# DLRM forward pass: embedding lookups, pairwise dot products and a top MLP

A Trainium2 kernel in raw Bass, and a series of changes to it. Each change is traced through the code, then its result is given.

The kernel handles 2048 samples as 16 tiles in four blocks. For each tile Pool gathers 16 embedding rows per sample into `rows` by indirect DMA, and the tensor engine transposes them in groups through three short PSUM banks; the other ten features are looked up per block by multiplying one-hot columns with table chunks that are split into a high and a low float32r part. ACT and DVE copy turned groups, looked-up vectors and dense features into `combined`, from which `dot_tile` forms all pairwise dots, and these travel through a DRAM scratch into `pairs` for a three-layer MLP. The low part of each table is written over the bytes of its `whole_table`. Every engine runs its own static program, and counting semaphores such as `half_done`, `turned_done`, `dots_done` and `gathered` order all reuse of buffers and banks.

## The inputs

The reference program's inputs, by name, type and shape:

~~~text
r_dense_features: float32 [2048, 128]
ids: int32 [2048, 26]
tbl_0: float32 [1250, 128]
tbl_1: float32 [1000, 128]
tbl_2: float32 [1250, 128]
tbl_3: float32 [12500, 128]
tbl_4: float32 [1250, 128]
tbl_5: float32 [1000, 128]
tbl_6: float32 [125000, 128]
tbl_7: float32 [1000, 128]
tbl_8: float32 [1250, 128]
tbl_9: float32 [1000, 128]
tbl_10: float32 [12500, 128]
tbl_11: float32 [1250, 128]
tbl_12: float32 [1250, 128]
tbl_13: float32 [1250, 128]
tbl_14: float32 [1250, 128]
tbl_15: float32 [1250, 128]
tbl_16: float32 [1250, 128]
tbl_17: float32 [1000, 128]
tbl_18: float32 [1250, 128]
tbl_19: float32 [1250, 128]
tbl_20: float32 [1000, 128]
tbl_21: float32 [1250, 128]
tbl_22: float32 [1000, 128]
tbl_23: float32 [12500, 128]
tbl_24: float32 [1000, 128]
tbl_25: float32 [1000, 128]
W_top1: float32 [607, 512]
b_top1: float32 [512]
W_top2: float32 [512, 256]
b_top2: float32 [256]
W_top3: float32 [256, 1]
~~~

## The kernel

This version passes the check below.

~~~python
from contextlib import ExitStack
import numpy as np
import concourse.bass as bass
from concourse import mybir
F32, F32R, I32 = mybir.dt.float32, mybir.dt.float32r, mybir.dt.int32
ALU = mybir.AluOpType
RELU, ABS = mybir.ActivationFunctionType.Relu, mybir.ActivationFunctionType.Abs
P = 128
BATCH, D, FEATURES = 2048, 128, 26
TILES = BATCH // P
PER_BLOCK = 4
BLOCKS = TILES // PER_BLOCK
LAST = BLOCKS - 1
COLS = PER_BLOCK * P
PER_HALF = 2
HALF_COLS = PER_HALF * P
VECTORS = FEATURES + 1
REACH = (VECTORS - 1) // 2
PAIRS = VECTORS * REACH
H1, H2 = 512, 256
LAYER1, LAYER2 = H1 // P, H2 // P
TABLE_ROWS = [1250, 1000, 1250, 12500, 1250, 1000, 125000, 1000, 1250, 1000, 12500, 1250, 1250, 1250, 1250, 1250, 1250,
              1000, 1250, 1250, 1000, 1250, 1000, 12500, 1000, 1000]
SLOT_FEATURES = [6, 3, 10, 23, 2, 4, 8, 11, 12, 13, 14, 15, 16, 18, 19, 21, 0, 1, 5, 7, 9, 17, 20, 22, 24, 25]
SLOT_VECTORS = [0] + [f + 1 for f in SLOT_FEATURES]
GATHERED = [16, 16, 16, 16]
MOST_GATHERED = max(GATHERED)
IN_BLOCK = [FEATURES - n for n in GATHERED]
BLOCK_OF = [m for m in range(BLOCKS) for _ in range(IN_BLOCK[m])]
LOOKS = len(BLOCK_OF)
FIRST_LOOK = [sum(IN_BLOCK[:m]) for m in range(BLOCKS + 1)]
LOOK_FEATURE = [SLOT_FEATURES[GATHERED[m] + s - FIRST_LOOK[m]] for s, m in enumerate(BLOCK_OF)]
ROWS_K = 125
ROWS_SPRAY = ROWS_K - ROWS_K % 16
CHUNKS = [TABLE_ROWS[f] // ROWS_K for f in LOOK_FEATURE]
TABLE_PLACES = 4
HOT_PLACES = 20
ID_PLACES = 3
LOOK_PLACES = 15
SPLIT_AHEAD = 2
HIGH, LOW = range(2)
GROUPS = [[4, 4, 4, 4] for _ in range(BLOCKS)]
IN_QUAD = 4
QUADS = P // IN_QUAD
AT_ONCE = 2
SQUARE = AT_ONCE * VECTORS
HALF_P = P // AT_ONCE
SPAN = P // IN_QUAD
LOADED = VECTORS + SPAN
PER_BANK = 8
FILLS = QUADS // PER_BANK
WRAPPED = VECTORS + REACH
F_PER_K = P // REACH
K_PAIRS = F_PER_K * REACH
K_TILES = 1 + PAIRS // K_PAIRS
PAIR_SLICES = K_TILES - 1
STORES = 2 * IN_QUAD
PAIR_LOADS = PAIR_SLICES * IN_QUAD
WEIGHT_LOADS = 7
SHORT_BANKS, LOOK_BANKS, OUT_BANKS = 3, 2, 2
ROW_COLS = {8: 0, 10: 16}
UNITS = [(m, 0, COLS) for m in range(LAST)] + [(LAST, 0, HALF_COLS), (LAST, HALF_COLS, HALF_COLS + P),
                                               (LAST, HALF_COLS + P, COLS)]
STORED = [(t, PER_HALF) for t in range(0, TILES - PER_HALF, PER_HALF)] + [(TILES - 2, 1), (TILES - 1, 1)]
OUTS = LAYER1 + LAYER2 + 1
FIRST, SECOND, THIRD = range(LAYER1), range(LAYER1, LAYER1 + LAYER2), LAYER1 + LAYER2
HALVES_AFTER = [[6, 5, 5, 4] for _ in range(LAST)]
OUTS_AFTER = [4, 6, 7, 7]
FIRST_MOVES = [8, 8, 8, 8]
PART_PAIRS = [(HIGH, HIGH), (HIGH, LOW), (LOW, HIGH)]
SPLIT_WEIGHTS = 2
SPLIT_BESIDE = 2
ACT_HOTS = [1, 2, 4, 5, 7, 8]
LOOKS_BEFORE_TURN = 4
def group_slots(t, g):
    sizes = GROUPS[t // PER_BLOCK]
    first = sum(sizes[:g])
    return range(first, first + sizes[g])
def n_groups(t):
    return len(GROUPS[t // PER_BLOCK])
def groups_by(t):
    return sum(n_groups(i) for i in range(t + 1))
def evens_by(t):
    return sum((n_groups(i) + 1) // 2 for i in range(t + 1))
def odds_by(t):
    return sum(n_groups(i) // 2 for i in range(t + 1))
def turn_use(t, g):
    return groups_by(t - 1) + t * FILLS + g
def fill_use(t, b):
    return groups_by(t) + t * FILLS + b
def gathered_by(t, g):
    return sum(len(group_slots(i, g)) for i in range(t % 2, t + 1, 2) if g < n_groups(i))
def halves(s):
    c = CHUNKS[s]
    return [range(c // 2), range(c // 2, c)]
def chunks_before(s):
    return sum(CHUNKS[:s])
HALF_ENDS = [chunks_before(s) + part[-1] + 1 for s in range(LOOKS) for part in halves(s)]
def runs_of(s, h):
    part = halves(s)[h]
    place, n = (chunks_before(s) + part[0]) % HOT_PLACES, len(part)
    first = min(n, HOT_PLACES - place)
    return [run for run in ((part[0], first, place), (part[0] + first, n - first, 0)) if run[1]]
def by_act(half):
    s, h = divmod(half, 2)
    return h == 1 and s in ACT_HOTS
def hots_by_act(half):
    return sum(by_act(i) for i in range(half + 1))
def hots_by_dve(half):
    return half + 1 - hots_by_act(half)
def free_places(half):
    if HALF_ENDS[half] <= HOT_PLACES:
        return 0
    last_read = HALF_ENDS[half] - 1 - HOT_PLACES
    return 1 + next(i for i, end in enumerate(HALF_ENDS) if last_read < end)
def look_steps(half):
    s, h = divmod(half, 2)
    part = list(halves(s)[h])
    return [("look", s, part[:2]), ("look", s, part[2:])]
def out_steps(v):
    return ([("product", v, i, k) for i in FIRST for k in range(K_TILES)]
            + [("product", v, i, k) for i in SECOND for k in range(LAYER1)] + [("third", v)])
def matmuls(step):
    return 2 * len(step[2]) if step[0] == "look" else 2
def merge(looks, outs, spread):
    at = [(spread * (i + 0.5) / len(looks), 0, i) for i in range(len(looks))]
    at += [((i + 0.5) / len(outs), 1, i) for i in range(len(outs))]
    return [(looks, outs)[which][i] for _, which, i in sorted(at)]
def work_after(t):
    m, u = divmod(t, PER_BLOCK)
    if m == LAST:
        half, one, two = out_steps(LAST), out_steps(LAST + 1), out_steps(LAST + 2)
        return [out_steps(LAST - 1)[:12], out_steps(LAST - 1)[12:-1], [],
                half[4:-1] + one[:2] + half[-1:] + one[2:-1] + two[:2] + one[-1:] + two[2:]][u]
    first = 2 * FIRST_LOOK[m + 1] + sum(HALVES_AFTER[m][:u])
    looks = [step for half in range(first, first + HALVES_AFTER[m][u]) for step in look_steps(half)]
    outs = out_steps(m - 1)[sum(OUTS_AFTER[:u]):sum(OUTS_AFTER[:u + 1])] if m > 0 else []
    if u == 0:
        return looks[:2 * SPLIT_BESIDE] + merge(looks[2 * SPLIT_BESIDE:], outs, 1.0)
    return merge(looks, outs, 0.8 if u == PER_BLOCK - 1 else 1.0)
def steps_after(t):
    ahead = [("turn", t + 1, g) for g in range(n_groups(t + 1))] if t + 1 < TILES else []
    m, u = divmod(t, PER_BLOCK)
    if m > 1 and u == 0:
        ahead = out_steps(m - 2)[-1:] + ahead
    if t == TILES - 2:
        ahead = ahead[:-1] + out_steps(LAST - 1)[-1:] + out_steps(LAST)[:4] + ahead[-1:]
    return ahead + work_after(t)
STEPS = [steps_after(t) for t in range(TILES)]
START = [step for half in range(2 * IN_BLOCK[0]) for step in look_steps(half)]
START[4 * LOOKS_BEFORE_TURN:4 * LOOKS_BEFORE_TURN] = [("turn", 0, g) for g in range(n_groups(0))]
def done_in(steps):
    ends = []
    for step in steps:
        if step[0] == "turn":
            ends.append(step)
        elif step[0] == "look" and step[2][-1] == CHUNKS[step[1]] - 1:
            ends.append(("look", step[1]))
        elif step[0] == "third":
            ends.append(("out", step[1], THIRD))
        elif step[0] == "product" and step[3] == (K_TILES if step[2] in FIRST else LAYER1) - 1:
            ends.append(("out", step[1], step[2]))
    return ends
ENDS = [done_in(steps) for steps in STEPS]
def looks_in(t):
    return [end[1] for end in ENDS[t] if end[0] == "look"]
def moves_by(t):
    return sum(len(move_parts(tile)) for tile in range(t + 1))
def move_parts(t):
    m, u = divmod(t, PER_BLOCK)
    wrap = -FIRST_LOOK[m] % LOOK_PLACES
    parts = [(0, FIRST_MOVES[m]), (FIRST_MOVES[m], IN_BLOCK[m])] if u == 0 else [(0, IN_BLOCK[m])]
    cut = []
    for a, b in parts:
        cut += [(a, wrap), (wrap, b)] if a < wrap < b else [(a, b)]
    return cut
def out_number(v, i):
    return v * OUTS + i
def part_of(t):
    h = next(h for h, (first, tiles) in enumerate(STORED) if first <= t < first + tiles)
    return h, t - STORED[h][0]
def unit_parts(v):
    return [h for h, (first, _) in enumerate(STORED) if unit_of(first)[0] == v]
def unit_of(t):
    m, u = divmod(t, PER_BLOCK)
    v = next(v for v, (of, a, b) in enumerate(UNITS) if of == m and a <= u * P < b)
    return v, u - UNITS[v][1] // P
def unit_tiles(v):
    return (UNITS[v][2] - UNITS[v][1]) // P
def pair_rows():
    at = {}
    for a in range(VECTORS):
        for b in range(a + 1, VECTORS):
            at[a, b] = D + len(at)
    rows = []
    for f in range(VECTORS):
        for k in range(1, REACH + 1):
            pair = SLOT_VECTORS[f], SLOT_VECTORS[(f + k) % VECTORS]
            rows.append(at[min(pair), max(pair)])
    return rows
def build(nc, dense, ids, ids_by_feature, tables, W1, b1, W2, b2, W3, y):
    with ExitStack() as ctx:
        def sb(name, shape, dt=F32):
            return ctx.enter_context(nc.sbuf_tensor(name, shape, dt))
        def sem(name):
            return ctx.enter_context(nc.semaphore(name))
        def bank(name):
            return ctx.enter_context(nc.psum_tensor(name, [P, 512], F32))
        all_ids = sb("all_ids", [P, TILES, MOST_GATHERED], I32)
        spread_ids = sb("spread_ids", [P, ID_PLACES, COLS], I32)
        rows = sb("rows", [P, 2, MOST_GATHERED, D])
        whole_table, low_table, high_table = [], [], []
        for i in range(TABLE_PLACES):
            shape = [P, max(CHUNKS[s] for s in range(i, LOOKS, TABLE_PLACES)), D]
            with nc.sbuf_tensor(f"whole_table{i}", shape, F32) as whole:
                pass
            whole_table.append(whole)
            low_table.append(sb(f"low_table{i}", shape, F32R))
            high_table.append(sb(f"high_table{i}", shape, F32R))
        table_parts = [high_table, low_table]
        one_hot = sb("one_hot", [P, HOT_PLACES, COLS], F32R)
        chunk_row = {c: sb(f"chunk_row{c}", [P, c]) for c in sorted(set(CHUNKS))}
        identity = sb("identity", [P, P])
        ones = sb("ones", [P, 1])
        first_use = sb("first_use", [P, 1])
        looked_up = sb("looked_up", [P, LOOK_PLACES, COLS])
        all_combined = sb("all_combined", [P, P * VECTORS + LOADED - SQUARE])
        combined = all_combined[:, 0:P * VECTORS].rearrange("d (p v) -> d p v", v=VECTORS)
        all_dots = sb("all_dots", [P, SQUARE * PER_HALF * QUADS])
        with nc.sbuf_tensor("dense_cols", [P, 2, COLS], F32) as dense_cols:
            pass
        low_dense = sb("low_dense", [P, 2, COLS], F32R)
        high_dense = sb("high_dense", [P, COLS], F32R)
        with nc.sbuf_tensor("pairs", [P, PAIR_SLICES, COLS], F32) as pairs:
            pass
        low_pairs = sb("low_pairs", [P, PAIR_SLICES, COLS], F32R)
        high_pairs = sb("high_pairs", [P, PAIR_SLICES, COLS], F32R)
        with nc.sbuf_tensor("w1_again", [P, H1], F32) as w1_again:
            pass
        hidden1 = sb("hidden1", [P, LAYER1, COLS])
        hidden2 = sb("hidden2", [P, LAYER2, PER_BLOCK, P])
        with nc.sbuf_tensor("w1", [P, K_TILES, H1], F32) as w1:
            pass
        low_w1 = sb("low_w1", [P, K_TILES, H1], F32R)
        high_w1 = sb("high_w1", [P, K_TILES, H1], F32R)
        w1_parts = [high_w1, low_w1]
        pairs_parts = [high_pairs, low_pairs]
        w2 = sb("w2", [P, LAYER1, H2])
        w3 = sb("w3", [P, LAYER2])
        bias1 = sb("bias1", [P, LAYER1])
        bias2 = sb("bias2", [P, LAYER2])
        y_sb = sb("y_sb", [P, TILES])
        block_scratch = [nc.dram_tensor(f"block_scratch{i}", (P, WRAPPED, PER_HALF * QUADS), F32).ap() for i in range(2)]
        last_scratch = [nc.dram_tensor(f"last_scratch{i}", (P, WRAPPED, STORED[2 * LAST + i][1] * QUADS), F32).ap()
                        for i in range(len(STORED) - 2 * LAST)]
        short_bank = [bank(f"short_bank{i}") for i in range(SHORT_BANKS)]
        row_bank = bank("row_bank")
        look_bank = [bank(f"look_bank{i}") for i in range(LOOK_BANKS)]
        out_bank = [bank(f"out_bank{i}") for i in range(OUT_BANKS)]
        ids_loaded = sem("ids_loaded")
        spread_loaded = [sem(f"spread_loaded{i}") for i in range(ID_PLACES)]
        table_loaded = [sem(f"table_loaded{i}") for i in range(TABLE_PLACES)]
        table_high = sem("table_high")
        table_split = sem("table_split")
        weights_loaded = sem("weights_loaded")
        weights_folded = sem("weights_folded")
        weights_high = sem("weights_high")
        weights_split = sem("weights_split")
        weights_whole = sem("weights_whole")
        inputs_high = sem("inputs_high")
        inputs_split = sem("inputs_split")
        identity_cleared = sem("identity_cleared")
        constants_ready = sem("constants_ready")
        row_bank_ready = sem("row_bank_ready")
        gathered = [[sem(f"gathered{i}_{g}") for g in range(max(len(of) for of in GROUPS))] for i in range(2)]
        dense_loaded = [sem(f"dense_loaded{i}") for i in range(2)]
        one_hot_ready = sem("one_hot_ready")
        act_distances = sem("act_distances")
        act_hot_ready = sem("act_hot_ready")
        ones_ready = sem("ones_ready")
        half_done = sem("half_done")
        look_copied = sem("look_copied")
        look_moved = sem("look_moved")
        turned_done = sem("turned_done")
        even_copied = sem("even_copied")
        odd_copied = sem("odd_copied")
        dense_copied = sem("dense_copied")
        dots_done = sem("dots_done")
        dots_copied = sem("dots_copied")
        out_done = sem("out_done")
        out_copied = sem("out_copied")
        late_copied = sem("late_copied")
        scratch_stored = [sem(f"scratch_stored{i}") for i in range(5)]
        pairs_loaded = [sem(f"pairs_loaded{i}") for i in range(4)]
        y_stored = sem("y_stored")
        block = ctx.enter_context(nc.Block())
        ids_by_tile = ids.rearrange("(p t) f -> p t f", t=TILES)
        def fill_bank(t, b):
            return short_bank[fill_use(t, b) % SHORT_BANKS]
        def turn_bank(t, g):
            return short_bank[turn_use(t, g) % SHORT_BANKS]
        def bank_row(c):
            return row_bank[:, ROW_COLS[c]:ROW_COLS[c] + c]
        def group_views(t, g):
            slots = group_slots(t, g)
            return (combined[:, :, 1 + slots[0]:2 + slots[-1]],
                    turn_bank(t, g)[:, 0:len(slots) * P].rearrange("d (s p) -> d p s", s=len(slots)))
        def landed(t, g):
            return gathered[t % 2][g], 16 * gathered_by(t, g)
        def part_stored(h):
            if h < 2 * LAST:
                return scratch_stored[h % 2], STORES * 16 * (h // 2 + 1)
            return scratch_stored[2 + h - 2 * LAST], STORES * 16
        def loaded(v):
            return pairs_loaded[max(0, v - LAST + 1)], PAIR_LOADS * len(unit_parts(v)) * 16 * (v + 1 if v < LAST else 1)
        def copied(n):
            return (out_copied, n + 1) if n < LAST * OUTS else (late_copied, n + 1 - LAST * OUTS)
        def dots_of(h):
            first, tiles = STORED[h]
            at = first % PER_HALF * SQUARE * QUADS
            return all_dots[:, at:at + SQUARE * tiles * QUADS].rearrange("p (c q) -> p c q", c=SQUARE)
        def weight_parts(w):
            return w[:, 0, :], w[0:K_PAIRS, 1:K_TILES, :]
        def input_views(m):
            return [(dense_cols[:, m % 2, :], high_dense[:], low_dense[:, m % 2, :]),
                    (pairs[0:K_PAIRS], high_pairs[0:K_PAIRS], low_pairs[0:K_PAIRS])]
        def scratch_of(h):
            return block_scratch[h % 2] if h < 2 * LAST else last_scratch[h - 2 * LAST]
        def store_dots(h, j):
            to, of = scratch_of(h)[j * SPAN:(j + 1) * SPAN], dots_of(h)
            row, c = j // AT_ONCE * HALF_P + j % AT_ONCE * VECTORS, j % AT_ONCE * VECTORS
            return [(to[:, 1:VECTORS, :], of[row:row + SPAN, c + 1:c + VECTORS, :]),
                    (to[:, VECTORS:WRAPPED, :], of[row:row + SPAN, c:c + REACH, :])]
        def load_pairs(v, h, k, j):
            first, tiles = STORED[h]
            u = first - UNITS[v][0] * PER_BLOCK - UNITS[v][1] // P
            to = pairs[0:K_PAIRS, k, UNITS[v][1]:UNITS[v][2]].rearrange("p (j q) -> p j q", j=IN_QUAD)
            step = WRAPPED + 1
            at = step * F_PER_K * k + 1
            of = scratch_of(h)[j * SPAN:(j + 1) * SPAN].rearrange("f g q -> (f g) q")[at:at + step * F_PER_K]
            of = of.rearrange("(f k) q -> f k q", k=step)[:, 0:REACH]
            return to[:, j, u * QUADS:(u + tiles) * QUADS], of
        def bias_and_place(v, i):
            m, a, b = UNITS[v]
            of = out_bank[out_number(v, i) % OUT_BANKS]
            if i in FIRST:
                return bias1[:, i:i + 1], hidden1[:, i, a:b], of[:, 0:b - a]
            o = i - LAYER1
            return (bias2[:, o:o + 1],
                    hidden2[:, o, a // P:b // P, :].rearrange("h u (i j) -> h j u i", j=IN_QUAD),
                    of[:, 0:b - a].rearrange("h (j u i) -> h j u i", j=IN_QUAD, u=unit_tiles(v)))
        def result_and_place(v):
            m, a, b = UNITS[v]
            return (y_sb[:, m * PER_BLOCK + a // P:m * PER_BLOCK + b // P],
                    out_bank[out_number(v, THIRD) % OUT_BANKS][:, a // P:b // P])
        @block.sync
        def _(sp):
            def load_dense(m):
                if m > 1:
                    sp.wait_ge(out_done, out_number(m - 2, LAYER1))
                    sp.wait_ge(dense_copied, (m - 1) * PER_BLOCK)
                sp.dma_start(dense_cols[:, m % 2, :], dense[:, m * COLS:(m + 1) * COLS]).then_inc(dense_loaded[m % 2], 16)
            def load_ids(s):
                i = s % ID_PLACES
                sp.dma_start(spread_ids[:, i, :], ids_by_feature[s:s + 1, :].to_broadcast([P, COLS])).then_inc(
                    spread_loaded[i], 16)
            def load_table(s):
                i = s % TABLE_PLACES
                t = tables[LOOK_FEATURE[s]].rearrange("(p c) d -> p c d", c=CHUNKS[s])
                for a, b in ((0, ROWS_SPRAY), (ROWS_SPRAY, ROWS_K)):
                    sp.dma_start(whole_table[i][a:b, 0:CHUNKS[s], :], t[a:b]).then_inc(table_loaded[i], 16)
            def load_ahead(s):
                if s + ID_PLACES < LOOKS:
                    sp.wait_ge(one_hot_ready, hots_by_dve(2 * s + 1))
                    if by_act(2 * s + 1):
                        sp.wait_ge(act_hot_ready, hots_by_act(2 * s + 1))
                    load_ids(s + ID_PLACES)
                if s + TABLE_PLACES < LOOKS:
                    sp.wait_ge(half_done, 2 * (s + 1))
                    load_table(s + TABLE_PLACES)
            def load_weights():
                sp.dma_start(w1[:, 0, :], W1[0:D, :]).then_inc(weights_loaded, 16)
                sp.dma_start(w1_again[:], W1[D + PAIRS:D + PAIRS + D, :]).then_inc(weights_loaded, 16)
                sp.dma_start(w1[0:K_PAIRS, 1:K_TILES, :],
                             W1[D:D + PAIRS, :].rearrange("(k p) n -> p k n", p=K_PAIRS)).then_inc(weights_loaded, 16)
                sp.dma_start(w2[:], W2.rearrange("(k p) n -> p k n", p=P)).then_inc(weights_loaded, 16)
                with nc.allow_non_contiguous_dma(reason="a few hundred words of biases, once"):
                    sp.dma_start(w3[:], W3.rearrange("(k p) o -> p (k o)", p=P)).then_inc(weights_loaded, 16)
                    sp.dma_start(bias1[:], b1.rearrange("(k p) -> p k", p=P)).then_inc(weights_loaded, 16)
                    sp.dma_start(bias2[:], b2.rearrange("(k p) -> p k", p=P)).then_inc(weights_loaded, 16)
            def store_part(h, samples):
                sp.wait_ge(dots_copied, sum(STORED[h]) * FILLS)
                if h > 1 and h % 2 == 0 and h < 2 * LAST:
                    sp.wait_ge(*loaded(h // 2 - 1))
                for j in samples:
                    for to, of in store_dots(h, j):
                        sp.dma_start(to, of).then_inc(part_stored(h)[0], 16)
            def load_part(h, samples):
                v = unit_of(STORED[h][0])[0]
                sp.wait_ge(*part_stored(h))
                if v > 0:
                    sp.wait_ge(out_done, out_number(UNITS[v][0] - 1, LAYER1))
                for j in samples:
                    for k in range(PAIR_SLICES):
                        to, of = load_pairs(v, h, k, j)
                        sp.dma_start(to, of).then_inc(loaded(v)[0], 16)
            sp.dma_start(all_ids[:], ids_by_tile).then_inc(ids_loaded, 16)
            for s in range(ID_PLACES):
                load_ids(s)
                load_table(s)
            for s in range(ID_PLACES, TABLE_PLACES):
                load_table(s)
            load_dense(0)
            load_dense(1)
            for s in range(IN_BLOCK[0]):
                load_ahead(s)
            for t in range(TILES):
                m, u = divmod(t, PER_BLOCK)
                looks = looks_in(t)
                last = t == TILES - 1
                ends = [h for h, part in enumerate(STORED) if t + 1 == sum(part)]
                for h in ends:
                    store_part(h, range(IN_QUAD // 2) if last else range(IN_QUAD))
                for h in ends:
                    if h % 2 == 1 or h >= 2 * LAST:
                        load_part(h, range(IN_QUAD // 2) if last else range(IN_QUAD))
                for s in looks:
                    load_ahead(s)
                if u == PER_BLOCK - 2 and m < LAST:
                    load_part(2 * m, range(IN_QUAD))
                if t == 0:
                    load_weights()
                if u == PER_BLOCK - 2 and m > 0 and m + 1 < BLOCKS:
                    load_dense(m + 1)
            sp.wait_ge(*copied(LAST * OUTS - 1))
            sp.wait_ge(*copied(len(UNITS) * OUTS - 1))
            sp.dma_start(y.rearrange("(p t) o -> p (t o)", t=TILES), y_sb[:]).then_inc(y_stored, 16)
            sp.wait_ge(y_stored, 16)
        @block.gpsimd
        def _(pool):
            def gather(t):
                for g in range(n_groups(t)):
                    for slot in group_slots(t, g):
                        nc.gpsimd.indirect_dma_start(
                            rows[:, t % 2, slot, :], None, tables[SLOT_FEATURES[slot]][:, :],
                            bass.IndirectOffsetOnAxis(ap=all_ids[:, t, slot:slot + 1], axis=0)).then_inc(gathered[t % 2][g], 16)
            nc.gpsimd.memset(ones[:], 1.0).then_inc(ones_ready, 1)
            nc.gpsimd.memset(identity[:], 0.0).then_inc(identity_cleared, 1)
            nc.gpsimd.memset(all_combined[:, P * VECTORS:], 0.0).then_inc(constants_ready, 1)
            for c in chunk_row:
                nc.gpsimd.iota(chunk_row[c][:], pattern=[[1, c]], base=0, channel_multiplier=c,
                               allow_small_or_imprecise_dtypes=True).then_inc(constants_ready, 1)
            pool.wait_ge(identity_cleared, 1)
            nc.gpsimd.affine_select(out=identity[:], in_=identity[:], compare_op=ALU.not_equal, fill=1.0, base=0,
                                    pattern=[[-1, P]], channel_multiplier=1).then_inc(constants_ready, 1)
            pool.wait_ge(ids_loaded, 16)
            gather(0)
            gather(1)
            for t in range(TILES - 2):
                pool.wait_ge(turned_done, groups_by(t))
                gather(t + 2)
        @block.tensor
        def _(pe):
            def look_up(s, chunks):
                c_all = CHUNKS[s]
                if chunks[0] == 0:
                    if s >= LOOK_BANKS:
                        pe.wait_ge(look_copied, s - LOOK_BANKS + 1)
                    pe.wait_ge(table_split, s + 1)
                h = int(chunks[0] >= c_all // 2)
                if by_act(2 * s + h):
                    pe.wait_ge(act_hot_ready, hots_by_act(2 * s + h))
                else:
                    pe.wait_ge(one_hot_ready, hots_by_dve(2 * s + h))
                for c in chunks:
                    for part in (HIGH, LOW):
                        last = nc.tensor.matmul(look_bank[s % LOOK_BANKS][:], table_parts[part][s % TABLE_PLACES][0:ROWS_K, c, :],
                                                one_hot[0:ROWS_K, (chunks_before(s) + c) % HOT_PLACES, :],
                                                start=(c == 0 and part == HIGH), stop=(c == c_all - 1 and part == LOW))
                if chunks[-1] in (c_all // 2 - 1, c_all - 1):
                    last.then_inc(half_done, 1)
            def out_use(v, i):
                return out_bank[out_number(v, i) % OUT_BANKS]
            def wait_for_bank(v, i):
                if out_number(v, i) >= OUT_BANKS:
                    pe.wait_ge(*copied(out_number(v, i) - OUT_BANKS))
            def product(v, i, k):
                m, a, b = UNITS[v]
                if k == 0:
                    wait_for_bank(v, i)
                out = out_use(v, i)[:, 0:b - a]
                if i in FIRST:
                    rows_k, last_k = (P if k == 0 else K_PAIRS), K_TILES - 1
                    if m < LAST:
                        if i == 0 and k == 0:
                            pe.wait_ge(weights_split, 1)
                            pe.wait_ge(inputs_split, m + 1)
                        of_parts = ([high_dense[:], low_dense[:, m % 2, :]] if k == 0 else
                                    [of[0:K_PAIRS, k - 1, :] for of in pairs_parts])
                        for weight, of in PART_PAIRS:
                            last = nc.tensor.matmul(out, w1_parts[weight][0:rows_k, k, i * P:(i + 1) * P], of_parts[of],
                                                    start=(k == 0 and weight == of), stop=(k == last_k and weight == LOW))
                    else:
                        if i == 0 and k == 0:
                            pe.wait_ge(weights_whole, 1)
                            pe.wait_ge(dense_loaded[m % 2], (m // 2 + 1) * 16)
                        if i == 0 and k == 1:
                            pe.wait_ge(*loaded(v))
                        of = dense_cols[:, m % 2, a:b] if k == 0 else pairs[0:K_PAIRS, k - 1, a:b]
                        last = nc.tensor.matmul(out, w1[0:rows_k, k, i * P:(i + 1) * P], of, start=(k == 0), stop=(k == last_k))
                else:
                    o, last_k = i - LAYER1, LAYER1 - 1
                    pe.wait_ge(*copied(out_number(v, k)))
                    last = nc.tensor.matmul(out, w2[:, k, o * P:(o + 1) * P], hidden1[:, k, a:b], start=(k == 0),
                                            stop=(k == last_k))
                if k == last_k:
                    last.then_inc(out_done, 1)
            def third(v):
                m, a, b = UNITS[v]
                wait_for_bank(v, THIRD)
                pe.wait_ge(*copied(out_number(v, THIRD) - 1))
                for u in range(a // P, b // P):
                    for k in range(LAYER2):
                        last = nc.tensor.matmul(out_use(v, THIRD)[:, u:u + 1], hidden2[:, k, u, :], w3[:, k:k + 1],
                                                start=(k == 0), stop=(k == LAYER2 - 1))
                last.then_inc(out_done, 1)
            def wait_for_use(n):
                before = n - SHORT_BANKS
                if before < 0:
                    return
                t = next(t for t in range(TILES) if before < fill_use(t, FILLS))
                if before >= fill_use(t, 0):
                    pe.wait_ge(dots_copied, t * FILLS + before - fill_use(t, 0) + 1)
                elif (before - turn_use(t, 0)) % 2 == 0:
                    pe.wait_ge(even_copied, evens_by(t - 1) + (before - turn_use(t, 0)) // 2 + 1)
                else:
                    pe.wait_ge(odd_copied, odds_by(t - 1) + (before - turn_use(t, 0)) // 2 + 1)
            def turn_group(t, g):
                wait_for_use(turn_use(t, g))
                if t == 0 and g == 0:
                    pe.wait_ge(constants_ready, 2 + len(chunk_row))
                pe.wait_ge(*landed(t, g))
                for q, slot in enumerate(group_slots(t, g)):
                    last = nc.tensor.transpose(turn_bank(t, g)[:, q * P:(q + 1) * P], rows[:, t % 2, slot, :], identity[:])
                last.then_inc(turned_done, 1)
            def dot_tile(t):
                pe.wait_ge(even_copied, evens_by(t))
                pe.wait_ge(odd_copied, odds_by(t))
                pe.wait_ge(dense_copied, t + 1)
                pe.wait_ge(look_moved, moves_by(t))
                for b in range(FILLS):
                    wait_for_use(fill_use(t, b))
                    for q in range(PER_BANK):
                        for j in range(0, IN_QUAD, AT_ONCE):
                            at = ((b * PER_BANK + q) * IN_QUAD + j) * VECTORS
                            row = j // AT_ONCE * HALF_P
                            last = nc.tensor.matmul(fill_bank(t, b)[row:row + LOADED, q * SQUARE:(q + 1) * SQUARE],
                                                    all_combined[:, at:at + LOADED], all_combined[:, at:at + SQUARE],
                                                    start=True, stop=True)
                    last.then_inc(dots_done, 1)
            def work(steps):
                for kind, *of in steps:
                    if kind == "look":
                        look_up(*of)
                    elif kind == "product":
                        product(*of)
                    elif kind == "third":
                        third(*of)
                    else:
                        turn_group(*of)
            work(START)
            for t in range(TILES):
                dot_tile(t)
                work(STEPS[t])
        @block.scalar
        def _(act):
            def high_part(s):
                if s >= LOOKS:
                    return
                i, c = s % TABLE_PLACES, CHUNKS[s]
                if s >= TABLE_PLACES:
                    act.wait_ge(half_done, 2 * (s - TABLE_PLACES + 1))
                act.wait_ge(table_loaded[i], (s // TABLE_PLACES + 1) * 32)
                nc.scalar.copy(high_table[i][0:ROWS_K, 0:c, :], whole_table[i][0:ROWS_K, 0:c, :]).then_inc(table_high, 1)
            def make_half(half):
                s, h = divmod(half, 2)
                act.wait_ge(spread_loaded[s % ID_PLACES], (s // ID_PLACES + 1) * 16)
                if free_places(half):
                    act.wait_ge(half_done, free_places(half))
                for c in halves(s)[h]:
                    row = chunk_row[CHUNKS[s]][:, c:c + 1]
                    last = nc.scalar.activation(one_hot[:, (chunks_before(s) + c) % HOT_PLACES, :],
                                                spread_ids[:, s % ID_PLACES, :], ABS, bias=row, scale=-1.0)
                last.then_inc(act_distances, 1)
                act.wait_ge(act_distances, hots_by_act(half))
                for c, n, place in runs_of(s, h):
                    hots = one_hot[:, place:place + n, :]
                    last = nc.scalar.activation(hots, hots, RELU, bias=ones[:, 0:1], scale=-1.0)
                last.then_inc(act_hot_ready, 1)
            def copy_look(s):
                if s >= LOOK_PLACES:
                    act.wait_ge(look_moved, moves_by(BLOCK_OF[s - LOOK_PLACES] * PER_BLOCK + PER_BLOCK - 1))
                act.wait_ge(half_done, 2 * (s + 1))
                nc.scalar.copy(looked_up[:, s % LOOK_PLACES, :], look_bank[s % LOOK_BANKS][:]).then_inc(look_copied, 1)
            def wait_for_tile(t):
                if t > 0:
                    act.wait_ge(dots_done, t * FILLS)
            def move_looks(t, first, last):
                m, u = divmod(t, PER_BLOCK)
                for a, b in move_parts(t):
                    if u == 0 and not first <= a < last:
                        continue
                    s = FIRST_LOOK[m] + a
                    act.wait_ge(look_copied, FIRST_LOOK[m] + b)
                    wait_for_tile(t)
                    place = s % LOOK_PLACES
                    nc.scalar.copy(combined[:, :, 1 + GATHERED[m] + a:1 + GATHERED[m] + b],
                                   looked_up[:, place:place + b - a, u * P:(u + 1) * P].rearrange("d n p -> d p n")).then_inc(
                                       look_moved, 1)
            def copy_dense(t):
                m, u = divmod(t, PER_BLOCK)
                v, place = unit_of(t)
                _, a, b = UNITS[v]
                act.wait_ge(dense_loaded[m % 2], (m // 2 + 1) * 16)
                wait_for_tile(t)
                nc.scalar.copy(
                    combined[:, :, 0].rearrange("d (i j) -> d j i", j=IN_QUAD),
                    dense_cols[:, m % 2, a:b].rearrange("d (j u i) -> d u j i", j=IN_QUAD, u=unit_tiles(v))[:, place]).then_inc(
                        dense_copied, 1)
            def copy_group(t, g):
                act.wait_ge(turned_done, groups_by(t - 1) + g + 1)
                wait_for_tile(t)
                to, of = group_views(t, g)
                nc.scalar.copy(to, of).then_inc(odd_copied, 1)
            def copy_dots(t, b):
                h, place = part_of(t)
                if h > 0 and place == 0 and b == 0:
                    act.wait_ge(*part_stored(min(h - 1, 2 * LAST)))
                act.wait_ge(dots_done, t * FILLS + b + 1)
                at = place * QUADS + b * PER_BANK
                nc.scalar.copy(dots_of(h)[:, :, at:at + PER_BANK],
                               fill_bank(t, b)[:, 0:PER_BANK * SQUARE].rearrange("p (q c) -> p c q", q=PER_BANK)).then_inc(
                                   dots_copied, 1)
            def copy_out(v, i):
                if (v, i) == (0, 0):
                    act.wait_ge(weights_loaded, WEIGHT_LOADS * 16)
                act.wait_ge(out_done, out_number(v, i) + 1)
                if i == THIRD:
                    to, of = result_and_place(v)
                    nc.scalar.copy(to, of).then_inc(out_copied, 1)
                else:
                    bias, to, of = bias_and_place(v, i)
                    nc.scalar.activation(to, of, RELU, bias=bias).then_inc(out_copied, 1)
            def high_weights():
                act.wait_ge(weights_folded, 1)
                for to, of in zip(weight_parts(high_w1), weight_parts(w1)):
                    last = nc.scalar.copy(to, of)
                last.then_inc(weights_high, 1)
            def high_inputs(m):
                act.wait_ge(*loaded(m))
                for whole, high, _ in input_views(m):
                    last = nc.scalar.copy(high, whole)
                last.then_inc(inputs_high, 1)
            def copy_ends(ends):
                for kind, *of in ends:
                    if kind == "turn":
                        t, g = of
                        if g == 0 and t > PER_BLOCK and t % PER_BLOCK == 1:
                            high_inputs(t // PER_BLOCK - 1)
                        if g == 0 and t > 0:
                            move_looks(t, 0, FIRST_MOVES[t // PER_BLOCK])
                        if g % 2 == 1:
                            copy_group(t, g)
                    elif kind == "look":
                        s, = of
                        copy_look(s)
                        m = BLOCK_OF[s]
                        if s == FIRST_MOVES[0] - 1:
                            move_looks(0, 0, FIRST_MOVES[0])
                        if s == FIRST_LOOK[m + 1] - 1:
                            move_looks(m * PER_BLOCK, FIRST_MOVES[m], IN_BLOCK[m])
                        high_part(s + SPLIT_AHEAD)
                        if s + SPLIT_AHEAD in ACT_HOTS[1:]:
                            make_half(2 * (s + SPLIT_AHEAD) + 1)
                    elif of[0] < LAST:
                        copy_out(*of)
            act.wait_ge(ones_ready, 1)
            nc.scalar.activation(first_use[:], ones[:], ABS)
            high_part(0)
            act.wait_ge(constants_ready, 2 + len(chunk_row))
            high_part(1)
            make_half(2 * ACT_HOTS[0] + 1)
            start = done_in(START)
            copy_ends(start[:LOOKS_BEFORE_TURN])
            copy_dense(0)
            copy_ends(start[LOOKS_BEFORE_TURN:])
            for t in range(TILES):
                for b in range(FILLS):
                    copy_dots(t, b)
                if t + 1 < TILES:
                    copy_dense(t + 1)
                    copy_ends(ENDS[t])
                if t == SPLIT_WEIGHTS:
                    high_weights()
            v, h = len(UNITS) - 1, len(STORED) - 1
            act.wait_ge(dots_copied, TILES * FILLS)
            for j in range(IN_QUAD // 2, IN_QUAD):
                for to, of in store_dots(h, j):
                    nc.scalar.dma_start(to, of).then_inc(part_stored(h)[0], 16)
            act.wait_ge(*part_stored(h))
            act.wait_ge(out_done, out_number(LAST - 1, LAYER1))
            for j in range(IN_QUAD // 2, IN_QUAD):
                for k in range(PAIR_SLICES):
                    to, of = load_pairs(v, h, k, j)
                    nc.scalar.dma_start(to, of).then_inc(loaded(v)[0], 16)
        @block.vector
        def _(dve):
            def split_table(s):
                i, c = s % TABLE_PLACES, CHUNKS[s]
                dve.wait_ge(table_high, s + 1)
                nc.vector.tensor_tensor(low_table[i][0:ROWS_K, 0:c, :], whole_table[i][0:ROWS_K, 0:c, :],
                                        high_table[i][0:ROWS_K, 0:c, :], ALU.subtract).then_inc(table_split, 1)
            def make_half(half):
                s, h = divmod(half, 2)
                if h == 0:
                    dve.wait_ge(spread_loaded[s % ID_PLACES], (s // ID_PLACES + 1) * 16)
                if free_places(half):
                    dve.wait_ge(half_done, free_places(half))
                for c, n, place in runs_of(s, h):
                    last = nc.vector.tensor_tensor(
                        one_hot[:, place:place + n, :], spread_ids[:, s % ID_PLACES:s % ID_PLACES + 1, :].to_broadcast([P, n, COLS]),
                        bank_row(CHUNKS[s])[:, c:c + n].unsqueeze(2).to_broadcast([P, n, COLS]), ALU.is_equal)
                last.then_inc(one_hot_ready, 1)
                if h == 1 or by_act(half + 1):
                    split_table(s)
            def copy_group(t, g):
                dve.wait_ge(turned_done, groups_by(t - 1) + g + 1)
                if t > 0:
                    dve.wait_ge(dots_done, t * FILLS)
                to, of = group_views(t, g)
                nc.vector.tensor_copy(to, of).then_inc(even_copied, 1)
            def copy_out(v, i):
                dve.wait_ge(out_done, out_number(v, i) + 1)
                if i == THIRD:
                    to, of = result_and_place(v)
                    nc.vector.tensor_copy(to, of).then_inc(late_copied, 1)
                else:
                    bias, to, of = bias_and_place(v, i)
                    nc.vector.tensor_scalar(to, of, bias, 0.0, ALU.add, ALU.max).then_inc(late_copied, 1)
            def fold_weights():
                dve.wait_ge(weights_loaded, WEIGHT_LOADS * 16)
                nc.vector.tensor_tensor(w1[:, 0, :], w1[:, 0, :], w1_again[:], ALU.add).then_inc(weights_folded, 1)
            def low_weights():
                dve.wait_ge(weights_high, 1)
                for to, of, high in zip(weight_parts(low_w1), weight_parts(w1), weight_parts(high_w1)):
                    last = nc.vector.tensor_tensor(to, of, high, ALU.subtract)
                last.then_inc(weights_split, 1)
            def whole_weights():
                dve.wait_ge(out_done, out_number(LAST - 1, LAYER1))
                for to, low, high in zip(weight_parts(w1), weight_parts(low_w1), weight_parts(high_w1)):
                    last = nc.vector.tensor_tensor(to, high, low, ALU.add)
                last.then_inc(weights_whole, 1)
            def low_inputs(m):
                dve.wait_ge(inputs_high, m + 1)
                for whole, high, low in input_views(m):
                    last = nc.vector.tensor_tensor(low, whole, high, ALU.subtract)
                last.then_inc(inputs_split, 1)
            def make(made, count):
                for half in range(made, min(made + count, 2 * LOOKS)):
                    if not by_act(half):
                        make_half(half)
                return min(made + count, 2 * LOOKS)
            dve.wait_ge(constants_ready, 2 + len(chunk_row))
            for c, row in chunk_row.items():
                nc.vector.tensor_copy(bank_row(c), row[:]).then_inc(row_bank_ready, 1)
            dve.wait_ge(row_bank_ready, len(chunk_row))
            made = make(0, 2 * LOOKS_BEFORE_TURN + 2)
            for g in range(0, n_groups(0), 2):
                copy_group(0, g)
            made = make(made, 2 * IN_BLOCK[0] - made + 4)
            for t in range(LAST * PER_BLOCK):
                for g in range(0, n_groups(t + 1), 2):
                    copy_group(t + 1, g)
                if t > 0 and t % PER_BLOCK == 0:
                    low_inputs(t // PER_BLOCK - 1)
                made = make(made, HALVES_AFTER[t // PER_BLOCK][t % PER_BLOCK])
                if t == SPLIT_WEIGHTS - 1:
                    fold_weights()
                if t == SPLIT_WEIGHTS:
                    low_weights()
            for t in range(LAST * PER_BLOCK, TILES):
                if t + 1 < TILES:
                    for g in range(0, n_groups(t + 1), 2):
                        copy_group(t + 1, g)
                if t == LAST * PER_BLOCK:
                    low_inputs(LAST - 1)
                if t == TILES - 3:
                    whole_weights()
                for kind, *of in ENDS[t]:
                    if kind == "out" and of[0] >= LAST:
                        copy_out(*of)
_INS = (['r_dense_features', 'ids'] + [f'tbl_{i}' for i in range(FEATURES)]
        + ['W_top1', 'b_top1', 'W_top2', 'b_top2', 'W_top3'])
def kernel(**inputs):
    import concourse.bacc as bacc
    from concourse.bass_utils import run_bass_kernel_spmd as run
    nc = bacc.Bacc("TRN2", target_bir_lowering=False, num_devices=1)
    order = list(range(D)) + pair_rows() + list(range(D + PAIRS, D + PAIRS + D))
    arrays, args = {}, {}
    for name in _INS:
        a = np.asarray(inputs[name])
        if name == 'W_top1':
            a = a[np.array(order)]
        if name == 'ids':
            a = a[:, SLOT_FEATURES[:MOST_GATHERED]]
        if name == 'r_dense_features':
            a = a.reshape(QUADS, IN_QUAD, TILES, D)
            columns = []
            for m, first, last in UNITS:
                t = a[:, :, m * PER_BLOCK + first // P:m * PER_BLOCK + last // P, :]
                columns.append(t.transpose(3, 1, 2, 0).reshape(D, last - first))
            a = np.concatenate(columns, axis=1)
        a = np.ascontiguousarray(a)
        arrays["in_" + name] = a
        args[name] = nc.dram_tensor("in_" + name, a.shape, mybir.dt.from_np(a.dtype), kind="ExternalInput").ap()
    a = np.asarray(inputs['ids']).reshape(P, BLOCKS, PER_BLOCK, FEATURES).transpose(1, 3, 2, 0)
    a = np.ascontiguousarray(a[BLOCK_OF, LOOK_FEATURE].reshape(LOOKS, COLS))
    arrays["in_ids_by_feature"] = a
    by_feature = nc.dram_tensor("in_ids_by_feature", a.shape, mybir.dt.from_np(a.dtype), kind="ExternalInput").ap()
    y = nc.dram_tensor("out_y", (BATCH, 1), F32, kind="ExternalOutput").ap()
    build(nc, args['r_dense_features'], args['ids'], by_feature, [args[f'tbl_{i}'] for i in range(FEATURES)],
          args['W_top1'], args['b_top1'], args['W_top2'], args['b_top2'], args['W_top3'], y)
    return run(nc, [arrays], core_ids=[0]).results[0]["out_y"]
~~~

## The check

Each version is built for the chip and then run in the instruction-level simulator with its race detector on. The run must end, and the outputs must be finite and agree with the reference within bounds. A version can fail by a data race (a PSUM bank conflict among them), a semaphore race, a deadlock, NaN or inf, wrong values, a read of memory that it has not written, or a refusal by the build. The simulator fills memory that was never written with NaN and refuses most reads of bytes that still belong to an earlier tile.

## Change 1, to the kernel above

This one passes the check and is taken as given; a later change starts from it.

~~~diff
--- before.py
+++ after.py
@@ -42,6 +42,7 @@
 GROUPS = [[4, 4, 4, 4] for _ in range(BLOCKS)]
 IN_QUAD = 4
 QUADS = P // IN_QUAD
+ROW_TILES = 3
 AT_ONCE = 2
 SQUARE = AT_ONCE * VECTORS
 HALF_P = P // AT_ONCE
@@ -272,7 +273,7 @@
         identity_cleared = sem("identity_cleared")
         constants_ready = sem("constants_ready")
         row_bank_ready = sem("row_bank_ready")
-        gathered = [[sem(f"gathered{i}_{g}") for g in range(max(len(of) for of in GROUPS))] for i in range(2)]
+        gathered = [[sem(f"gathered{i}_{g}") for g in range(max(len(of) for of in GROUPS))] for i in range(ROW_TILES)]
         dense_loaded = [sem(f"dense_loaded{i}") for i in range(2)]
         one_hot_ready = sem("one_hot_ready")
         act_distances = sem("act_distances")
~~~

## Change 2, on top of change 1

~~~diff
--- before.py
+++ after.py
@@ -90,7 +90,7 @@
 def fill_use(t, b):
     return groups_by(t) + t * FILLS + b
 def gathered_by(t, g):
-    return sum(len(group_slots(i, g)) for i in range(t % 2, t + 1, 2) if g < n_groups(i))
+    return sum(len(group_slots(i, g)) for i in range(t % ROW_TILES, t + 1, ROW_TILES) if g < n_groups(i))
 def halves(s):
     c = CHUNKS[s]
     return [range(c // 2), range(c // 2, c)]
@@ -209,7 +209,7 @@
             return ctx.enter_context(nc.psum_tensor(name, [P, 512], F32))
         all_ids = sb("all_ids", [P, TILES, MOST_GATHERED], I32)
         spread_ids = sb("spread_ids", [P, ID_PLACES, COLS], I32)
-        rows = sb("rows", [P, 2, MOST_GATHERED, D])
+        rows = sb("rows", [P, ROW_TILES, MOST_GATHERED, D])
         whole_table, low_table, high_table = [], [], []
         for i in range(TABLE_PLACES):
             shape = [P, max(CHUNKS[s] for s in range(i, LOOKS, TABLE_PLACES)), D]
@@ -307,7 +307,7 @@
             return (combined[:, :, 1 + slots[0]:2 + slots[-1]],
                     turn_bank(t, g)[:, 0:len(slots) * P].rearrange("d (s p) -> d p s", s=len(slots)))
         def landed(t, g):
-            return gathered[t % 2][g], 16 * gathered_by(t, g)
+            return gathered[t % ROW_TILES][g], 16 * gathered_by(t, g)
         def part_stored(h):
             if h < 2 * LAST:
                 return scratch_stored[h % 2], STORES * 16 * (h // 2 + 1)
@@ -443,8 +443,8 @@
                 for g in range(n_groups(t)):
                     for slot in group_slots(t, g):
                         nc.gpsimd.indirect_dma_start(
-                            rows[:, t % 2, slot, :], None, tables[SLOT_FEATURES[slot]][:, :],
-                            bass.IndirectOffsetOnAxis(ap=all_ids[:, t, slot:slot + 1], axis=0)).then_inc(gathered[t % 2][g], 16)
+                            rows[:, t % ROW_TILES, slot, :], None, tables[SLOT_FEATURES[slot]][:, :],
+                            bass.IndirectOffsetOnAxis(ap=all_ids[:, t, slot:slot + 1], axis=0)).then_inc(gathered[t % ROW_TILES][g], 16)
             nc.gpsimd.memset(ones[:], 1.0).then_inc(ones_ready, 1)
             nc.gpsimd.memset(identity[:], 0.0).then_inc(identity_cleared, 1)
             nc.gpsimd.memset(all_combined[:, P * VECTORS:], 0.0).then_inc(constants_ready, 1)
@@ -455,11 +455,11 @@
             nc.gpsimd.affine_select(out=identity[:], in_=identity[:], compare_op=ALU.not_equal, fill=1.0, base=0,
                                     pattern=[[-1, P]], channel_multiplier=1).then_inc(constants_ready, 1)
             pool.wait_ge(ids_loaded, 16)
-            gather(0)
-            gather(1)
-            for t in range(TILES - 2):
-                pool.wait_ge(turned_done, groups_by(t))
-                gather(t + 2)
+            for t in range(ROW_TILES):
+                gather(t)
+            for t in range(ROW_TILES, TILES):
+                pool.wait_ge(turned_done, groups_by(t - ROW_TILES))
+                gather(t)
         @block.tensor
         def _(pe):
             def look_up(s, chunks):
@@ -542,7 +542,7 @@
                     pe.wait_ge(constants_ready, 2 + len(chunk_row))
                 pe.wait_ge(*landed(t, g))
                 for q, slot in enumerate(group_slots(t, g)):
-                    last = nc.tensor.transpose(turn_bank(t, g)[:, q * P:(q + 1) * P], rows[:, t % 2, slot, :], identity[:])
+                    last = nc.tensor.transpose(turn_bank(t, g)[:, q * P:(q + 1) * P], rows[:, t % ROW_TILES, slot, :], identity[:])
                 last.then_inc(turned_done, 1)
             def dot_tile(t):
                 pe.wait_ge(even_copied, evens_by(t))
@@ -805,7 +805,7 @@
 def kernel(**inputs):
     import concourse.bacc as bacc
     from concourse.bass_utils import run_bass_kernel_spmd as run
-    nc = bacc.Bacc("TRN2", target_bir_lowering=False, num_devices=1)
+    nc = bacc.Bacc("TRN2", target_bir_lowering=False, num_devices=1, dynamic_dma_scratch_size=8192)
     order = list(range(D)) + pair_rows() + list(range(D + PAIRS, D + PAIRS + D))
     arrays, args = {}, {}
     for name in _INS:
~~~

The change gives rows three tiles, indexes rows and gathered by ROW_TILES, starts three gathers ahead, and sets dynamic_dma_scratch_size to 8192. Two things are to be checked: whether gather(t) rewrites a tile of rows only after the transposes of tile t - ROW_TILES have read it, and whether the larger rows and the gathers' descriptors fit SBUF with that scratch size.

`gather(t)` writes `rows` at `t % ROW_TILES` and adds to `gathered[t % ROW_TILES][g]`; `turn_group` reads that place after `landed`, and `gathered_by` steps by `ROW_TILES`, so tiles 0, 3 and 6 wait for 64, 128 and 192. Tiles 0 to 2 fill fresh places. From t = 3 Pool waits for `turned_done` at `groups_by(t - ROW_TILES)` = 4 * (t - 2). Turns run in tile order, the last transpose of each group carries the increment, and matmuls complete in program order, so all transposes of tile t - 3 have read their rows.

`rows` grows by 16 * 128 * 4 = 8192 bytes per partition. The Trainium skill, "SBUF — State Buffer", gives 224 KiB with 16 KiB taken for descriptors; at 8192, 221,184 bytes remain, and the tensors sum to 219,844.

At most three tiles, 48 gathers, are outstanding. By the Trainium skill, "DMA: Bandwidth & Descriptors", a 128-partition transfer takes 9 * 16 = 144 descriptors of 16 bytes per side: 6912 in all. A ring over 16 partitions of 8192 bytes holds 8192.

Verdict: it passes the check.

Result: the version passed the check.

## Change 3, to the kernel above

~~~diff
--- before.py
+++ after.py
@@ -35,7 +35,7 @@
 CHUNKS = [TABLE_ROWS[f] // ROWS_K for f in LOOK_FEATURE]
 TABLE_PLACES = 4
 HOT_PLACES = 20
-ID_PLACES = 3
+ID_PLACES = 7
 LOOK_PLACES = 15
 SPLIT_AHEAD = 2
 HIGH, LOW = range(2)
@@ -804,7 +804,7 @@
 def kernel(**inputs):
     import concourse.bacc as bacc
     from concourse.bass_utils import run_bass_kernel_spmd as run
-    nc = bacc.Bacc("TRN2", target_bir_lowering=False, num_devices=1)
+    nc = bacc.Bacc("TRN2", target_bir_lowering=False, num_devices=1, dynamic_dma_scratch_size=8192)
     order = list(range(D)) + pair_rows() + list(range(D + PAIRS, D + PAIRS + D))
     arrays, args = {}, {}
     for name in _INS:
~~~

The change raises ID_PLACES to 7 and sets dynamic_dma_scratch_size to 8192. Two things are to be checked: whether the opening loop over range(ID_PLACES) and load_ahead load each table once, into a whole_table place whose earlier table has been read, and whether the larger spread_ids and the gathers' descriptors fit SBUF with that scratch size.

With `ID_PLACES` = 7, `for s in range(ID_PLACES):` pairs `load_ids(s)` with `load_table(s)` for s = 0 to 6, and the second loop, `range(ID_PLACES, TABLE_PLACES)`, is empty. `load_table(4)`, `load_table(5)` and `load_table(6)` go to places 0, 1 and 2 with no wait, and `load_ahead(0)` to `load_ahead(2)` load the same tables again.

`low_table[0]` is allocated over the released `whole_table[0]`. `split_table(0)` writes the low part of table 0 there, and the LOW matmuls of look 0 read it. Nothing orders the early load of table 4 after those reads. Once its rows land behind the split, chunks 0 to 7 belong to `whole_table[0]`, and the tensor engine's read of `low_table[0]` is refused. Places 1 and 2 have the same fault, but look 0 reads first. On a chip the look would use wrong rows.

Space does not decide: `spread_ids` grows by 4 * 2048 = 8192 bytes and the scratch gives back 8192, leaving 219,844 bytes of tensors in 221,184. Two tiles of gathers need 32 * 144 = 4608 descriptors per side, against 8192.

Verdict: it reads memory that it has not written, or goes out of bounds.

Result: the version read memory that it had not written, or went out of bounds.

~~~text
RuntimeError: Attempt to read data for sbuf tensor low_table0 (id: 10) accessed memory that's potentially conflicting with
  - whole_table0 (line 215, 
~~~

## Change 4, to the kernel above

~~~diff
--- before.py
+++ after.py
@@ -39,7 +39,7 @@
 LOOK_PLACES = 15
 SPLIT_AHEAD = 2
 HIGH, LOW = range(2)
-GROUPS = [[4, 4, 4, 4] for _ in range(BLOCKS)]
+GROUPS = [[4, 4, 4, 3, 1] for _ in range(BLOCKS)]
 IN_QUAD = 4
 QUADS = P // IN_QUAD
 AT_ONCE = 2
~~~

The change splits the sixteen gathered slots of each tile into five groups of 4, 4, 4, 3 and 1 instead of four groups of 4. Two things are to be checked: whether wait_for_use names the right count of even_copied, odd_copied or dots_copied for each reused short_bank, and whether turn_group and the two copy_group functions run in orders that cannot block one another.

A tile now makes nine uses of the short banks: `turn_use(t, g)` is 9t + g and `fill_use(t, b)` is 9t + 5 + b. DVE copies g = 0, 2, 4 and ACT copies g = 1, 3, matching `evens_by` and `odds_by`, which add 3 and 2 per tile. Use n waits for use n - 3. Turns 0 to 2 of tile t + 1 wait for `dots_copied` 4t + 2 to 4t + 4, turn 3 for `even_copied` 3(t + 1) + 1, and turn 4 for `odd_copied` 2(t + 1) + 1. Fills 0 to 2 wait for the copies of turns 2 to 4, and fill 3 for fill 0. Each count is the increment of the copy that empties that bank.

Each copy waits for `turned_done` of its own group. Turn 3 needs copy 0 and turn 4 needs copy 1, both of groups already turned. ACT's copy 1 can stand behind `high_inputs`, whose `loaded` wait needs only work of earlier steps. In `STEPS[14]` the third layer and four products stand before turn 4; ACT's copy 1 precedes them in `ENDS[14]`, and DVE issues `whole_weights` in its t = 13 trip, before it waits for turn 4. No engine blocks another.

Verdict: it passes the check.

Result: the version passed the check.

## Change 5, to the kernel above

~~~diff
--- before.py
+++ after.py
@@ -35,7 +35,7 @@
 CHUNKS = [TABLE_ROWS[f] // ROWS_K for f in LOOK_FEATURE]
 TABLE_PLACES = 4
 HOT_PLACES = 20
-ID_PLACES = 3
+ID_PLACES = 7
 LOOK_PLACES = 15
 SPLIT_AHEAD = 2
 HIGH, LOW = range(2)
@@ -405,12 +405,12 @@
                         to, of = load_pairs(v, h, k, j)
                         sp.dma_start(to, of).then_inc(loaded(v)[0], 16)
             sp.dma_start(all_ids[:], ids_by_tile).then_inc(ids_loaded, 16)
-            for s in range(ID_PLACES):
+            for s in range(TABLE_PLACES):
                 load_ids(s)
                 load_table(s)
-            for s in range(ID_PLACES, TABLE_PLACES):
-                load_table(s)
             load_dense(0)
+            for s in range(TABLE_PLACES, ID_PLACES):
+                load_ids(s)
             load_dense(1)
             for s in range(IN_BLOCK[0]):
                 load_ahead(s)
@@ -804,7 +804,7 @@
 def kernel(**inputs):
     import concourse.bacc as bacc
     from concourse.bass_utils import run_bass_kernel_spmd as run
-    nc = bacc.Bacc("TRN2", target_bir_lowering=False, num_devices=1)
+    nc = bacc.Bacc("TRN2", target_bir_lowering=False, num_devices=1, dynamic_dma_scratch_size=8192)
     order = list(range(D)) + pair_rows() + list(range(D + PAIRS, D + PAIRS + D))
     arrays, args = {}, {}
     for name in _INS:
~~~

The change raises ID_PLACES to 7, bounds the paired opening loads by TABLE_PLACES with the remaining load_ids after load_dense(0), and sets dynamic_dma_scratch_size to 8192. Two things are to be checked: whether the larger spread_ids and the gathers' descriptors fit SBUF, and whether the opening loads and load_ahead load each s once, into spread_ids and whole_table places that are free.

`spread_ids` takes 7 * 512 * 4 = 14,336 bytes of a partition, 8192 more than with three places. `dynamic_dma_scratch_size=8192` leaves 229,376 - 8192 = 221,184 bytes of the 224 KiB, and the tensors sum to 219,844. `rows` has two tiles, so at most 32 gathers are outstanding. Each takes 9 descriptors per side on 16 engines, 4608 in all, and a ring over 16 partitions of 8192 bytes holds 8192 of 16 bytes.

The paired loop runs s = 0 to 3, so tables 0 to 3 go to four distinct `whole_table` places. The second loop adds ids 4 to 6, so ids 0 to 6 take seven distinct places. `load_ahead(s)` brings table s + 4 after `half_done` reaches 2(s + 1), when the matmuls of look s have read both parts in that place, and ids s + 7 after `one_hot_ready` and, where ACT builds a half, `act_hot_ready` cover both halves of s. It runs once for each s from 0 to 39, so each load happens once, and `spread_loaded` counts 16 per use of a place, as `make_half` expects.

Verdict: it passes the check.

Result: the version passed the check.
